# A change to a kernel

A Trainium2 kernel in raw Bass for eight cores. Each change is traced through the code before it is run; then its result is given, and at the end why.

## The inputs

From the reference program:

~~~python
kernel_name = 'mk_seq_preln_d1_jaxref_1024_a084f7'
def setup_inputs(seed: int = 0):
    np.random.seed(seed)
    _w = jnp.asarray
    def _L0_attn_setup():
        import jax, jax.numpy as jnp
        import numpy as np
        D_MODEL = 1024
        NUM_HEADS = 16
        OMEGA_0 = 30.0
        D_K = D_MODEL // NUM_HEADS
        def _siren_uniform(key, shape, fan_in, omega_0=OMEGA_0):
            bound = np.sqrt(6.0 / fan_in) / omega_0
            return jax.random.uniform(key, shape, minval=-bound, maxval=bound, dtype=jnp.float32)
        key = jax.random.key(seed)
        ks = jax.random.split(key, 9)
        B, S = (2, 2048)
        x = jax.random.normal(ks[0], (B, S, D_MODEL), dtype=jnp.float32)
        Wq = _siren_uniform(ks[1], (D_MODEL, D_MODEL), D_MODEL)
        bq = _siren_uniform(ks[2], (D_MODEL,), D_MODEL)
        Wk = _siren_uniform(ks[3], (D_MODEL, D_MODEL), D_MODEL)
        bk = _siren_uniform(ks[4], (D_MODEL,), D_MODEL)
        Wv = _siren_uniform(ks[5], (D_MODEL, D_MODEL), D_MODEL)
        bv = _siren_uniform(ks[6], (D_MODEL,), D_MODEL)
        Wo = _siren_uniform(ks[7], (D_MODEL, D_MODEL), D_MODEL)
        bo = _siren_uniform(ks[8], (D_MODEL,), D_MODEL)
        return {'x': x, 'Wq': Wq, 'bq': bq, 'Wk': Wk, 'bk': bk, 'Wv': Wv, 'bv': bv, 'Wo': Wo, 'bo': bo}
    _L0_attn_in = _L0_attn_setup()
    def _L0_ffn_setup():
        import jax, jax.numpy as jnp
        import numpy as np
        def _bitlinear(x, w_latent):
            scale = jax.lax.stop_gradient(jnp.clip(jnp.mean(jnp.abs(w_latent), axis=1, keepdims=True), 1e-05, None))
            tern = jnp.clip(jnp.round(w_latent / scale), -1.0, 1.0)
            w = w_latent + jax.lax.stop_gradient(tern - w_latent)
            return x @ (w * scale).T
        key = jax.random.key(seed)
        ks = jax.random.split(key, 6)
        dim, hidden, rank = (1024, 4096, 16)
        B, S = (4, 4096)
        x = jax.random.normal(ks[0], (B, S, dim), dtype=jnp.float32)
        w_fc = 0.02 * jax.random.normal(ks[1], (hidden, dim), dtype=jnp.float32)
        w_proj = 0.02 * jax.random.normal(ks[2], (dim, hidden), dtype=jnp.float32)
        u = 0.02 * jax.random.normal(ks[3], (hidden, rank), dtype=jnp.float32)
        v = 0.02 * jax.random.normal(ks[4], (rank, dim), dtype=jnp.float32)
        fast_b = jax.random.normal(ks[5], (rank, rank), dtype=jnp.float32)
        gate = jnp.float32(0.05)
        return {'x': x, 'fast_b': fast_b, 'w_fc': w_fc, 'w_proj': w_proj, 'u': u, 'v': v, 'gate': gate}
    _L0_ffn_in = _L0_ffn_setup()
    _d = {
        "L0_attn_x": _L0_attn_in["x"],
        "L0_attn_Wq": _L0_attn_in["Wq"],
        "L0_attn_bq": _L0_attn_in["bq"],
        "L0_attn_Wk": _L0_attn_in["Wk"],
        "L0_attn_bk": _L0_attn_in["bk"],
        "L0_attn_Wv": _L0_attn_in["Wv"],
        "L0_attn_bv": _L0_attn_in["bv"],
        "L0_attn_Wo": _L0_attn_in["Wo"],
        "L0_attn_bo": _L0_attn_in["bo"],
        "L0_ffn_fast_b": _L0_ffn_in["fast_b"],
        "L0_ffn_w_fc": _L0_ffn_in["w_fc"],
        "L0_ffn_w_proj": _L0_ffn_in["w_proj"],
        "L0_ffn_u": _L0_ffn_in["u"],
        "L0_ffn_v": _L0_ffn_in["v"],
        "L0_ffn_gate": _L0_ffn_in["gate"],
    }
    _x0 = _d["L0_attn_x"]
    _d["L0_attn_x"] = jax.random.normal(jax.random.fold_in(jax.random.key(seed), 1), (4, 4096, 1024), dtype=_x0.dtype)
    del _x0
    return _d
~~~

## The kernel

This version passes the check below. Parts that the changes do not touch are left out, as marked.

~~~python
import numpy as np
import concourse.bass as bass
import concourse.mybir as mybir
from concourse.bass_utils import run_bass_kernel_spmd
F32 = mybir.dt.float32
F16 = mybir.dt.float16
BF16 = mybir.dt.bfloat16
AF = mybir.ActivationFunctionType
ALU = mybir.AluOpType
AX = mybir.AxisListType
D, T, FF = 1024, 2048, 4096
ZS = 30.0 / 8.0
EPS = 1e-5
LAM = 65.0 * 65.0 / 64.0
CA = 64.0 / 65.0
LCA = 65.0
KF = 65.0 / 64.0
RND = 12582912.0
NG = 160
# ... lines 20 to 49 stand in the diff
def pj_wo(tt):
# ... lines 51 to 62 stand in the diff
    def din(name, shape):
        return nc.dram_tensor(name, shape, F32, kind="ExternalInput").ap()
    def dscr(name, shape, dt):
        return nc.dram_tensor(name, shape, dt, kind="Internal").ap()
    x_h = (din("x_own", [T, D]), din("x_oth", [T, D]))
    xT_h = (din("xT_own", [D, T]), din("xT_oth", [D, T]))
    wT_h = (din("wqT", [D, D]), din("wkT", [D, D]), din("wvT", [D, D]), din("woT", [D, D]))
    bq_h, bk_h = din("bq", [128, 8]), din("bk", [128, 8])
    bv_h, bo_h = din("bv", [128, D]), din("bo", [128, D])
    wfc_h, wfcT_h = din("wfc", [FF, D]), din("wfcT", [D, FF])
    wpj_h, wpjT_h = din("wproj", [D, FF]), din("wprojT", [FF, D])
    uT_h, v_h = din("uT4", [128, FF]), din("v", [16, D])
    fbT_h, gate_h = din("fbT", [16, 16]), din("gate", [128, 1])
    out_h = nc.dram_tensor("out", [T, D], F32, kind="ExternalOutput").ap()
# ... lines 77 to 81 left out
    tfc_d = dscr("tfc_d", [D, FF], BF16)
    u_d = dscr("u_d", [128, FF], BF16)
    x1_d = dscr("x1_d", [T, D], F32)
    x2_d = [dscr(f"x2_d{b}", [128, 8192], BF16) for b in range(2)]
    B0 = 16512
    def at(name, off, shape, dt):
        return nc.alloc_sbuf_tensor_at(name, shape, dt, offset=B0 + off).ap()
    def ring(name, off, n, cols, dt, size):
        return [at(f"{name}{i}", off + i * cols * size, [128, cols], dt) for i in range(n)]
# ... lines 91 to 97 stand in the diff
    TV = ring("TV", 178176, 2, 512, F32, 4)
    VHL = ring("VHL", 182272, 2, 2048, BF16, 2)
    TC = ring("TC", 190464, 2, 512, F32, 4)
    TO = ring("TO", 194560, 2, 512, BF16, 2)
# ... lines 102 to 108 stand in the diff
    BV = at("BV", 204800, [128, 1024], F32)
    KS = [at(f"KS{c}", 32768 + 8192 * c, [128, 2048], F16) for c in range(6)]
    VS = [at(f"VS{c}", 36864 + 8192 * c, [128, 2048], BF16) for c in range(6)]
    SIN = ring("SIN", 81920, 3, 3072, F32, 4)
    LO = ring("LO", 118784, 2, 3072, BF16, 2)
# ... lines 114 to 120 stand in the diff
    L2 = ring("L2_", 73728, 2, 1024, BF16, 2)
    BO = at("BO", 77824, [128, 1024], F32)
    X2T = ring("X2T", 110592, 2, 8192, BF16, 2)
    PW1 = ring("PW1_", 81920, 2, 512, F32, 4)
    PR1 = at("PR1", 86016, [128, 1024], F32)
    TFC = ring("TFC", 32768, 2, 4096, BF16, 2)
    PW2 = ring("PW2_", 0, 2, 512, F32, 4)
    PR2 = at("PR2", 4096, [128, 1024], F32)
    X1 = ring("X1_", 0, 2, 1024, F32, 4)
    SPJ = at("SPJ", 8192, [128, 1024], F32)
    RT = ring("RT", 12288, 3, 512, F32, 4)
    XVS = at("XVS", 18432, [128, 512], BF16)
    U = at("U", 20480, [128, FF], BF16)
    TPJ = (ring("TPJa", 28672, 2, 1024, BF16, 2) + ring("TPJb", 49152, 30, 1024, BF16, 2))
    R2 = at("R2", 143360, [128, 32768], BF16)
    pos = [208896]
    def small(name, cols, dt=F32, size=4):
        ap = at(name, pos[0], [128, cols], dt)
# ... lines 139 to 152 left out
    mv2 = at("mv2", pos[0], [128, 32], F32)
    sd2, rr2, nm2 = ring("st2_", pos[0] + 128, 3, 16, F32, 4)
# ... lines 155 to 165 left out
    def w_f32(i, dc, eh):
        c = dc * 1024 + eh * 512
        return W[i % 3][:, c:c + 512]
# ... lines 169 to 189 left out
        return R2[:, c:c + 512]
    def sin_hi(g, a, b):
        return SIN[g % 3].bitcast(BF16).rearrange("p (n two) -> p n two", two=2)[:, a:b, 1]
    def k_st(pc, kt, hh, half):
        c = hh * 1024 + kt % 8 * 128 + half * 64
        return KS[(4 * pc + kt // 8) % 6][:, c:c + 64]
    def v_st(pc, kt, hl, hh):
        c = kt % 8 * 256 + hl * 128 + hh * 64
# ... lines 198 to 209 stand in the diff
    s_w = [sem(f"s_w{i}") for i in range(2)]
    s_kv = [sem(f"s_kv{i}") for i in range(6)]
    s_q = [sem(f"s_q{i}") for i in range(2)]
    s_bo, s_u, s_spj = sem("s_bo"), sem("s_u"), sem("s_spj")
    s_xb = [sem(f"s_xb{i}") for i in range(3)]
    s_tfc = [sem(f"s_tfc{i}") for i in range(2)]
    s_x2ld = [sem(f"s_x2ld{i}") for i in range(2)]
    s_x1 = [sem(f"s_x1_{i}") for i in range(2)]
# ... lines 218 to 224 left out
    s_mm, s_qkt, s_qkh, s_hl = sem("s_mm"), sem("s_qkt"), sem("s_qkh"), sem("s_hl")
    s_vt, s_vhi, s_vlo = sem("s_vt"), sem("s_vhi"), sem("s_vlo")
    s_xtfree, s_mv, s_sd, s_st = sem("s_xtfree"), sem("s_mv"), sem("s_sd"), sem("s_st")
    s_xc, s_xn, s_xh, s_x2 = sem("s_xc"), sem("s_xn"), sem("s_xh"), sem("s_x2")
    s_wab, s_mx, s_mxp, s_wsc = sem("s_wab"), sem("s_mx"), sem("s_mxp"), sem("s_wsc")
# ... lines 230 to 232 left out
    s_absp, s_rp, s_tpk = sem("s_absp"), sem("s_rp"), sem("s_tpk")
    s_fvp, s_fv = sem("s_fvp"), sem("s_fv")
# ... lines 235 to 238 left out
    s_xn2, s_hi2, s_lo2 = sem("s_xn2"), sem("s_hi2"), sem("s_lo2")
    s_trh, s_trl, s_trhe, s_trle = sem("s_trh"), sem("s_trl"), sem("s_trhe"), sem("s_trle")
    s_xvp, s_xvh, s_xvs = sem("s_xvp"), sem("s_xvh"), sem("s_xvs")
    s_fc, s_rt, s_fcf = sem("s_fc"), sem("s_rt"), sem("s_fcf")
    s_r2hi, s_r2lo = sem("s_r2hi"), sem("s_r2lo")
    s_pj, s_pjf = sem("s_pj"), sem("s_pjf")
    with nc.Block() as block:
        @block.sync
# ... lines 247 to 257 stand in the diff
                    sp.wait_ge(s_x2, 4 * (q - 2))
# ... lines 259 to 278 stand in the diff
                else:
                    sp.wait_ge(s_tk, j - 1)
                k, i = j // 9, j % 9
                src = (wfcT_h[i * 128:(i + 1) * 128, k * 512:(k + 1) * 512] if i < 8
                       else uT_h[:, k * 512:(k + 1) * 512])
                sp.dma_start(out=TC[j % 2], in_=src).then_inc(s_w[j % 2], 16)
            def store_task(j):
# ... lines 286 to 290 left out
            def store_qk(g):
                b, kind, j = group(g)
                n = qk_before(g)
                sp.wait_ge(s_hl, n + 1)
                dst, c = (q_d, b * 512) if kind == "q" else (k_d, b * 512)
# ... lines 296 to 303 left out
            def load_q(u):
                if u >= 2:
                    sp.wait_ge(s_z, 32 * (u - 1))
                for part in range(2):
                    src = q_d[u // 4, :, part, (u % 4) * 512:(u % 4 + 1) * 512]
                    sp.dma_start(out=QS[u % 2][part * 64:(part + 1) * 64, :]
                                 .rearrange("p (h t) -> p h t", t=512),
                                 in_=src.rearrange("(h p) t -> p h t", p=64)).then_inc(s_q[u % 2], 16)
            def load_k(pc, p):
# ... lines 313 to 316 left out
                for part in range(2):
                    src = k_d[pc, :, part, p * 1024:(p + 1) * 1024]
                    sp.dma_start(out=KS[c % 6][part * 64:(part + 1) * 64, :]
                                 .rearrange("p (h t) -> p h t", t=1024),
                                 in_=src.rearrange("(h p) t -> p h t", p=64)).then_inc(s_kv[c % 6], 16)
            def load_v(pc, p):
                c = 4 * pc + p
                sp.dma_start(out=VS[c % 6], in_=v_d[pc, :, p * 8:(p + 1) * 8, :].rearrange("p k e -> p (k e)")
                             ).then_inc(s_kv[c % 6], 16)
            sp.dma_start(out=bqk[:, 0:8], in_=bq_h).then_inc(s_small, 16)
            sp.dma_start(out=bqk[:, 8:16], in_=bk_h).then_inc(s_small, 16)
            sp.dma_start(out=gate, in_=gate_h).then_inc(s_small, 16)
            sp.dma_start(out=fbT[0:16, :], in_=fbT_h).then_inc(s_small, 16)
            for t in range(4):
# ... lines 331 to 356 stand in the diff
                if 1 <= i <= NG and group(i - 1)[1] != "v":
                    store_qk(i - 1)
                if 2 <= i <= NG + 1 and group(i - 2)[1] == "v" and v_before(i - 2) % 2 == 1:
                    store_v(v_before(i - 2) // 2)
                for j in range(NT):
                    if i == task_slot(j) + 1:
                        store_task(j)
# ... lines 364 to 369 stand in the diff
                        sp.wait_ge(s_hlst[r], 512)
                    for r in range(2):
                        sp.wait_ge(s_vst[r], 16 * 14)
                    sp.wait_ge(s_x2, 64)
                    load_q(0)
                    for p in range(4):
                        load_k(0, p)
                        if p < 3:
                            load_v(0, p)
            for r in range(2):
                sp.wait_ge(s_vst[r], 256)
            load_v(0, 3)
            for r in range(2):
                sp.wait_ge(s_tst[r], 16 * 36)
# ... lines 384 to 403 stand in the diff
                        load_v(pc + 1, p)
                if qt == 0 and pc < 7:
# ... lines 406 to 412 stand in the diff
                                     allow_slow_non_contiguous=True).then_inc(s_rpst, 16)
            sp.wait_ge(s_rpst, 32)
            def load_pr(dst):
                sp.dma_start(out=dst, in_=rp_d.to_broadcast([128, 1024])).then_inc(s_pr, 16)
            def load_pj(j):
                f, e = PJ[j]
                if j >= 2:
                    sp.wait_ge(s_tpk, j - 1)
                buf = PW1 if j < 20 else PW2
                sp.dma_start(out=buf[j % 2], in_=wpjT_h[f * 128:(f + 1) * 128, e * 512:(e + 1) * 512]
                             ).then_inc(s_pw[j % 2], 16)
            def load_xb(tt):
# ... lines 425 to 427 left out
                sp.dma_start(out=XB[tt % 3], in_=x_h[0][tt * 128:(tt + 1) * 128, :]
# ... lines 429 to 499 left out
        def _(pe):
            def stats_rows(b):
                pe.wait_ge(s_st, b + 1)
                if b > 0:
                    pe.wait_ge(s_bc, b)
                for n in range(8):
                    last = pe.matmul(PS[6 + n // 4][:, (n % 4) * 128:(n % 4 + 1) * 128],
                                     lhsT=st[:, n:n + 1].to_broadcast([128, 128]), rhs=idnf,
                                     start=True, stop=True)
# ... lines 509 to 514 stand in the diff
                    pe.wait_ge(s_rb, 5)
                for n in range(2):
                    last = pe.matmul(PS[5][:, n * 128:(n + 1) * 128],
                                     lhsT=mx2[:, 2 * i + n:2 * i + n + 1].to_broadcast([128, 128]),
                                     rhs=idnf, start=True, stop=True)
                last.then_inc(s_mxp, 1)
# ... lines 521 to 527 stand in the diff
                    pe.wait_ge(s_wsc, 4)
                for n in range(4):
                    last = pe.matmul(PS[5][:, n * 128:(n + 1) * 128],
                                     lhsT=rfc[:, 4 * k + n:4 * k + n + 1].to_broadcast([128, 128]),
                                     rhs=idnf, start=True, stop=True)
                last.then_inc(s_rbp, 1)
# ... lines 534 to 550 stand in the diff
                    if g == rb_slot(k) + 2:
                        scale_rows(k)
                if g in MAXROWS:
                    max_rows(MAXROWS[g])
                if g >= 5:
                    if group(g - 5)[1] != "v":
                        pe.wait_ge(s_qkt, qk_before(g - 5) + 1)
# ... lines 558 to 564 stand in the diff
                    if b == 0 and kind == "v" and j < 2:
                        pe.wait_ge(s_wc, 32 + 8 * j + dc + 1)
                    if kind == "v":
                        tt, eh = j // 2, j % 2
                        x = slice(tt * 128, (tt + 1) * 128)
                        pe.matmul(PS[g % 5], lhsT=xp_h(b, dc)[:, x], rhs=w_h(2, dc, eh),
                                  start=(dc == 0), stop=False)
                        last = pe.matmul(PS[g % 5], lhsT=xp_2(b, dc)[:, x], rhs=w_l(2, dc, eh),
                                         start=False, stop=(dc == 7))
                    else:
                        i = 0 if kind == "q" else 1
# ... lines 576 to 580 left out
                last.then_inc(s_mm, 1)
            pe.wait_ge(s_qkt, SQK)
            pe.wait_ge(s_vt, SV)
            pe.wait_ge(s_fv, 1)
# ... lines 585 to 720 left out
                        for hl in range(2):
                            last = pe.matmul(PS[3 + n % 3], lhsT=r2(hl, f)[:, tt * 128:(tt + 1) * 128],
                                             rhs=TPJ[f][:, eh * 512:(eh + 1) * 512],
                                             start=(k == 0 and hl == 0), stop=(k == 31 and hl == 1))
                    last.then_inc(s_pj, 1)
        @block.vector
        def _(ve):
# ... lines 728 to 739 stand in the diff
                last = ve.bn_aggr(mv[:, 2 * t:2 * t + 2], bst[:, o:o + 12])
                if t == 3:
                    last.then_inc(s_mv, 1)
            def ln_rows(b):
                ve.wait_ge(s_sd, b + 1)
                if b > 0:
                    ve.wait_ge(s_bcp, b)
                ve.drain()
                ve.tensor_copy(out=st[:, 0:4], in_=mv.rearrange("p (t j) -> p t j", j=2)[:, :, 0])
                ve.reciprocal(st[:, 4:8], sd).then_inc(s_st, 1)
# ... lines 750 to 756 left out
            def ln_mul(b, dc):
                if b > 0:
                    ve.wait_ge(s_xc, 8 * (b - 1) + dc + 1)
                ve.tensor_tensor(xt(b, dc), xt(b, dc), BC[:, 512:1024], ALU.mult).then_inc(s_xn, 1)
            def ln_x2(b, dc):
                ve.wait_ge(s_xh, 8 * b + dc + 1)
                ve.scalar_tensor_tensor(xp_2(b, dc), xp_h(b, dc), -CA, xt(b, dc),
                                        ALU.mult, ALU.add).then_inc(s_x2, 1)
            def w_max3(p):
                ve.wait_ge(s_wl[3][p], 16)
                ve.tensor_reduce(mxp[:, 8 + p:9 + p], W[0][:, p * 2048:(p + 1) * 2048],
                                 AX.X, ALU.max, apply_absolute_value=True)
            def w_max_all(i):
                if i < 3:
                    ve.wait_ge(s_wab, 8 * i + 8)
                c, n = 8 * (i % 2), 8 if i < 3 else 4
                ve.drain()
                ve.tensor_reduce(mx2[:, 2 * i:2 * i + 1], mxp[:, c:c + n], AX.X, ALU.max)
                if i < 2:
                    if i == 0:
                        ve.wait_ge(s_small, 64)
                    last = ve.tensor_reduce(mx2[:, 2 * i + 1:2 * i + 2], bqk[:, 8 * i:8 * i + 8],
                                            AX.X, ALU.max, apply_absolute_value=True)
                elif i == 2:
                    ve.wait_ge(s_bv, 16)
                    last = ve.tensor_reduce(mx2[:, 5:6], BV, AX.X, ALU.max, apply_absolute_value=True)
                else:
                    last = ve.memset(mx2[:, 7:8], 0.0)
                last.then_inc(s_mx, 1)
            def w_scales(i):
# ... lines 787 to 816 left out
                last.then_inc(s_wsc, 1)
                ve.drain()
            def conv(c):
                i, eh, dc = c // 16, c % 16 // 8, c % 8
                w = TC[c % 2] if c < 48 else CT
                ve.wait_ge(s_t1, c + 1)
                ve.tensor_scalar(w_h(i, dc, eh), w, 1.0 / LAM, 0.0, ALU.mult, ALU.add)
                ve.drain()
                ve.scalar_tensor_tensor(w_l(i, dc, eh), w_h(i, dc, eh), -LCA, w,
                                        ALU.mult, ALU.add).then_inc(s_wc, 1)
            def fv_task():
# ... lines 828 to 836 left out
                ve.tensor_tensor(o3[:, :, 96:112], f3, o3[:, :, 0:16], ALU.subtract).then_inc(s_fv, 1)
# ... lines 838 to 845 left out
            def scales_pj():
                ve.wait_ge(s_absp, 32)
                ve.tensor_reduce(spj[:, 0:8], spj_p.rearrange("p (r c) -> p r c", c=4), AX.X, ALU.add)
                ve.drain()
                ve.tensor_scalar(spj[:, 0:8], spj[:, 0:8], 1e-5, 0.0, ALU.max, ALU.add)
                ve.drain()
                ve.reciprocal(spj[:, 8:16], spj[:, 0:8]).then_inc(s_rp, 1)
# ... lines 853 to 882 left out
            def qk_low(g):
                n = qk_before(g)
# ... lines 885 to 888 left out
            def evict_v(g):
                n = v_before(g)
                ve.wait_ge(s_mm, g + 1)
# ... lines 892 to 897 left out
            bn_tile(0, 0)
            bn_tile(0, 1)
            bn_tile(0, 2)
            bn_tile(0, 3)
            ln_rows(0)
            for dc in range(8):
                ln_center0(dc)
# ... lines 905 to 913 stand in the diff
                b, kind, j = group(i)
                if kind == "v":
# ... lines 916 to 936 stand in the diff
                        ln_x2(c, r - 6)
                    if 4 <= r <= 11:
                        ln_mul(c, r - 4)
                for k in range(8):
                    if i == sc_slot(k):
                        scales_fc(k)
                for j in range(NT):
# ... lines 944 to 952 left out
                ve.wait_ge(s_sin, min(3 * g + 3, 1024))
                if g >= 2:
                    ve.wait_ge(s_pv, 3 * g - 3)
                ve.tensor_tensor(LO[g % 2][:, 0:n], SIN[g % 3][:, 0:n], sin_hi(g, 0, n),
                                 ALU.subtract).then_inc(s_lo, 1)
            for g in range(342):
                lo(g)
# ... lines 960 to 967 stand in the diff
                    w = 2 * tt + eh
                    x = XB[tt % 3][:, eh * 512:(eh + 1) * 512]
                    ve.wait_ge(s_wo, w + 1)
                    if eh == 0:
                        ve.wait_ge(s_xbb, tt + 1)
                    ve.scalar_tensor_tensor(x, PS[w % 4], gam, x, ALU.mult, ALU.add).then_inc(s_wev, 1)
                ve.drain()
# ... lines 975 to 1039 left out
                    x = X1[tt % 2][:, eh * 512:(eh + 1) * 512]
                    ve.tensor_tensor(x, p, x, ALU.add).then_inc(s_pjf, 1)
        @block.scalar
        def _(ac):
            def ln_sqrt(b):
                ac.wait_ge(s_mv, b + 1)
                ac.activation(out=sd, in_=mv.rearrange("p (t j) -> p t j", j=2)[:, :, 1], func=AF.Sqrt,
                              bias=eps, scale=1.0).then_inc(s_sd, 1)
# ... lines 1048 to 1054 stand in the diff
                i, eh, dc = c // 16, c % 16 // 8, c % 8
                if c % 16 == 0:
                    ac.wait_ge(s_wsc, i + 1)
                if c >= 2:
                    ac.wait_ge(s_wc, c - 1 if c < 48 else c)
                ac.activation(out=TC[c % 2] if c < 48 else CT, in_=w_f32(i, dc, eh), func=AF.Identity,
                              scale=lom(i)).then_inc(s_t1, 1)
            def bc_rows(b):
                ac.wait_ge(s_bcp, b + 1)
                if b > 0:
                    ac.wait_ge(s_xn, 8 * b)
                ac.activation(out=BC, in_=PSA[:, 3072:4096], func=AF.Identity, scale=1.0).then_inc(s_bc, 1)
            def rb_rows(k):
                ac.wait_ge(s_rbp, k + 1)
                if k > 0:
                    ac.wait_ge(s_tk, 9 * k)
                ac.activation(out=RB, in_=PS[5], func=AF.Identity, scale=1.0).then_inc(s_rb, 1)
            def abs_sum(n):
                ac.wait_ge(s_nat, 16 * (n + 1))
# ... lines 1074 to 1081 stand in the diff
                n, w = qk_before(g), 0 if kind == "q" else 1
                ac.wait_ge(s_mm, g + 1)
                if n >= 2:
                    ac.wait_ge(s_hl, n - 1)
                ac.activation(out=TQ[n % 2], in_=PS[g % 5], func=AF.Identity,
                              bias=beta[:, 8 * w + j:8 * w + j + 1], scale=alpha(w)).then_inc(s_qkt, 1)
                if n >= 3:
                    ac.wait_ge(s_hlst[n % 3], 16 * (n // 3))
                ac.wait_ge(s_qkt, n + 1)
                ac.activation(out=HL[n % 3][:, 0:512], in_=TQ[n % 2], func=AF.Identity,
                              scale=1.0 / LAM if kind == "q" else 1.0).then_inc(s_qkh, 1)
            def v_high(n):
# ... lines 1094 to 1096 left out
                ac.activation(out=vhl(n // 2, n % 2, 0),
                              in_=TV[n % 2].rearrange("p (c e) -> p c e", e=128),
                              func=AF.Identity, scale=1.0).then_inc(s_vhi, 1)
            def w_abs(i, p):
                if p % 2 == 0:
                    ac.wait_ge(s_wl[i][p // 2], 16)
                if i == 2:
                    ac.wait_ge(s_mx, 1)
                if i > 0 or p > 0:
                    ac.wait_ge(s_wab, 8 * i + p)
                c = 8 * (i % 2) + p
                ac.activation(out=WAB, in_=W[i][:, p * 1024:(p + 1) * 1024], func=AF.Abs, scale=1.0,
                              accum_out=mxp[:, c:c + 1]).then_inc(s_wab, 1)
            ac.wait_ge(s_eps, 1)
            ac.activation(out=misc[:, 6:7], in_=eps, func=AF.Sqrt, scale=1.0)
            ln_sqrt(0)
            bc_rows(0)
            for dc in range(8):
                ln_h(0, dc)
                if dc >= 3:
# ... lines 1117 to 1123 stand in the diff
                if kind != "v":
# ... lines 1125 to 1136 stand in the diff
                    if r == 2:
                        bc_rows(c)
                    if 5 <= r <= 12:
                        ln_h(c, r - 5)
                for k in range(8):
                    if i == rb_slot(k):
                        rb_rows(k)
# ... lines 1144 to 1149 stand in the diff
                if u > 0:
                    ac.wait_ge(s_o, u)
                ac.activation(out=TA, in_=PS[6 + u % 2], func=AF.Identity,
                              scale=2.0 ** -12).then_inc(s_oev, 1)
                ac.wait_ge(s_oev, u + 1)
                ac.activation(out=o_t(pc, 0, qt * 512, 512), in_=TA, func=AF.Identity,
                              scale=1.0).then_inc(s_ohi, 1)
            v_high(63)
            for s in range(1024):
                ac.wait_ge(s_z, s + 1)
                if s >= 9 and s % 3 == 0:
                    ac.wait_ge(s_lo, s // 3 - 2)
# ... lines 1162 to 1169 stand in the diff
            def tr_hi(tt):
                slot = tt // 4 % 2
                x = slice((tt % 4) * 128, (tt % 4 + 1) * 128)
                ac.wait_ge(s_trh, tt + 1)
                if tt == 8 or tt == 12:
                    ac.wait_ge(s_x2st[slot], 16)
                o = X2T[slot][:, 0:4096].rearrange("p (c t) -> p c t", t=512)[:, :, x]
                ac.activation(out=o, in_=PS[4].bitcast(BF16).rearrange("p (c t) -> p c t", t=128),
                              func=AF.Identity, scale=1.0).then_inc(s_trhe, 1)
            for tt in range(16):
                x = slice(tt, tt + 1)
                ac.wait_ge(s_mv2, tt + 1)
                ac.activation(out=sd2[:, x], in_=mv2[:, 2 * tt + 1:2 * tt + 2], func=AF.Sqrt, bias=eps,
                              scale=1.0).then_inc(s_sd2, 1)
# ... lines 1184 to 1188 left out
                ac.activation(out=XN[tt % 2], in_=XB[tt % 3], func=AF.Identity, bias=nm2[:, x],
                              scale=rr2[:, x]).then_inc(s_xn2, 1)
# ... lines 1191 to 1193 left out
                ac.activation(out=H2[tt % 2], in_=XN[tt % 2], func=AF.Identity,
                              scale=1.0).then_inc(s_hi2, 1)
            tr_hi(13)
            def r2_hi(c):
                f = c % 32
                ac.wait_ge(s_fcf, c + 1)
                ac.activation(out=r2(0, f), in_=RT[c % 3], func=AF.Identity, scale=1.0).then_inc(s_r2hi, 1)
            for nb in range(4):
# ... lines 1202 to 1205 left out
                ac.activation(out=XVS[0:112, :], in_=PS[6][0:112, :], func=AF.Identity,
                              scale=1.0).then_inc(s_xvh, 1)
                for f in range(32):
# ... lines 1209 to 1212 left out
                    ac.activation(out=RT[c % 3], in_=PS[c % 3], func=AF.Relu,
                                  scale=sfc2[:, f:f + 1]).then_inc(s_rt, 1)
# ... lines 1215 to 1219 left out
        @block.gpsimd
        def _(gp):
            gp.wait_ge(s_ones, 1)
            gp.affine_select(idnf, ONES, [[1, 128]], ALU.is_equal, 0.0, channel_multiplier=-1)
            gp.drain()
            gp.tensor_copy(out=idn, in_=idnf).then_inc(s_idn, 1)
            def center(b, dc):
                q = 2 * b + dc // 4
# ... lines 1228 to 1236 stand in the diff
                if kind == "v":
                    n = v_before(i)
                    gp.wait_ge(s_vhi, n + 1)
                    gp.tensor_tensor(vhl(n // 2, n % 2, 1), TV[n % 2].rearrange("p (c e) -> p c e", e=128),
                                     vhl(n // 2, n % 2, 0), ALU.subtract).then_inc(s_vlo, 1)
            def lo2(tt):
                gp.wait_ge(s_hi2, tt + 1)
                if tt >= 2:
# ... lines 1245 to 1255 left out
def kernel(L0_attn_x, L0_attn_Wq, L0_attn_bq, L0_attn_Wk, L0_attn_bk, L0_attn_Wv,
# ... lines 1257 to 1266 left out
    uT4 = np.zeros((128, FF), dtype=np.float32)
# ... lines 1268 to 1280 left out
    for c in range(8):
# ... lines 1282 to 1286 left out
        in_maps.append(m)
# ... lines 1288 to 1293 left out
~~~

## The check

Each version is built for the chip and then run in the instruction-level simulator with its race detector on. The run must end, and the outputs must be finite and agree with the reference within bounds. A version can fail by a data race, a semaphore race, a deadlock, NaN or inf, wrong values, a read of memory that it has not written, or a refusal by the build. The simulator fills memory that was never written with NaN and refuses most reads of bytes that still belong to an earlier tile. The race detector takes semaphore waits and drains, with what follows from them, as order. Queue order serves between TensorE's matmuls and transposes, except in the row-tile case below; on another engine it does not order a compute instruction's write after an earlier compute instruction's read, whatever the distance. It also counts as data races, when nothing orders them, two engines on one PSUM bank and 32-partition quadrant, reads included; two matmuls from different row tiles of one tiling mode into one bank and quadrant; and two Pool instructions in which different Q7 cores both read or both write the same 16 partitions, the cores being counted from each operand's start partition. A wait on an engine's compute instruction covers its earlier compute instructions. Most reads of SBUF or PSUM bytes last written under another tensor's name are refused, padding included.

## Change 1, to the kernel above

~~~diff
--- before.py
+++ after.py
@@ -20,30 +20,30 @@
 NT = 72
 NP = 64
 SQK, SV = 96, 64
-def g0(b):
-    return 24 * b if b < 4 else 96 + 16 * (b - 4)
+GROUPS = [(b, kind, j) for kind, b in (("q", 0), ("q", 1), ("k", 0), ("v", 0), ("k", 1), ("v", 1))
+          for j in range(8)]
+GROUPS += [(b, kind, j) for b in range(2, 8) for kind in ("qkv" if b < 4 else "kv") for j in range(8)]
+VCOUNT = [sum(kind == "v" for b, kind, j in GROUPS[:g]) for g in range(NG + 1)]
+FIRST_OF = [[g for g in range(NG) if GROUPS[g][0] == b][0] for b in range(8)]
+END_OF = [[g for g in range(NG) if GROUPS[g][0] == b][-1] + 1 for b in range(8)]
 def group(g):
-    if g < 96:
-        b, r = g // 24, g % 24
-        return (b, "q", r) if r < 8 else (b, "k", r - 8) if r < 16 else (b, "v", r - 16)
-    b, r = 4 + (g - 96) // 16, (g - 96) % 16
-    return (b, "k", r) if r < 8 else (b, "v", r - 8)
+    return GROUPS[g]
 def qk_before(g):
-    if g < 96:
-        return 16 * (g // 24) + min(g % 24, 16)
-    return 64 + 8 * ((g - 96) // 16) + min((g - 96) % 16, 8)
+    return g - VCOUNT[g]
 def v_before(g):
-    return g - qk_before(g)
+    return VCOUNT[g]
 def ln_slot(b):
-    return 9 if b == 1 else g0(b - 1) - 3
+    return 29 if b == 2 else FIRST_OF[b - 1] - 3
 def nat_slot(n):
-    return 11 + 4 * n
+    return 17 + 15 * n // 4
+def natp_slot(n):
+    return nat_slot(n) + 2
 def sc_slot(k):
     return nat_slot(4 * k + 3) + 1
 def rb_slot(k):
-    return 28 + 16 * k
+    return 33 + 15 * k
 def task_slot(j):
-    return 29 + 16 * (j // 9) + 16 * (j % 9) // 9
+    return 34 + 15 * (j // 9) + 15 * (j % 9) // 9
 PJ = [(f, e) for f in range(31, 21, -1) for e in range(2)]
 PJ += [(f, e) for f in (0, 1, 18, 19, 20, 21, 16, 17, *range(2, 16)) for e in range(2)]
 FIRST = [*range(22, 30), *(f for f, e in PJ[20:] if e == 0), 30, 31]
@@ -51,12 +51,15 @@
     return 20 * tt // 16
 def pj_fc(f):
     return 20 + 44 * f // 32
-CONV = {0: (8, 12), 1: (12, 16), 5: (16, 20), 6: (20, 24)}
-CONV.update({7 + q: (24 + 3 * q, 27 + 3 * q) for q in range(8)})
-CONV.update({100 + 3 * q: (48 + q, 49 + q) for q in range(16)})
-WABS = {1: (1, 0), 2: (1, 1), 4: (2, 0), 5: (2, 1)}
-WSC = {4: 1, 7: 2, 97: 3}
-MAXROWS = {5: 1, 8: 2, 101: 3}
+CONV = {0: [8, 9, 10, 11], 1: [12, 13, 14, 15]}
+for q in range(32):
+    CONV.setdefault(8 + 3 * q // 7, []).append(16 + q)
+for q in range(16):
+    CONV[105 + 3 * q] = [48 + q]
+WABS = {1: (1, 0), 2: (1, 2), 3: (1, 4), 4: (1, 6), 6: (2, 0), 7: (2, 2), 8: (2, 4), 9: (2, 6)}
+WALL = {5: 1, 10: 2, 100: 3}
+MAXROWS = {10: 1, 15: 2, 107: 3}
+WSC = {7: 1, 13: 2, 104: 3}
 ORDER = (2, 3, 0, 1)
 def build_nc():
     nc = bass.Bass("TRN2", target_bir_lowering=False)
@@ -91,7 +94,8 @@
     W = ring("W", 0, 3, 8192, F32, 4)
     XP = ring("XP", 98304, 2, 8192, F16, 2)
     XT = ring("XT", 131072, 3, 2048, F32, 4)
-    XTOK = ring("XTOK", 155648, 2, 1024, F32, 4)
+    XTOK = at("XTOK", 155648, [128, 1024], F32)
+    NATP = at("NATP", 159744, [128, 1024], F32)
     BC = at("BC", 163840, [128, 1024], F32)
     TQ = ring("TQ", 167936, 2, 512, F32, 4)
     HL = ring("HL", 172032, 3, 1024, F16, 2)
@@ -102,7 +106,7 @@
     WAB = at("WAB", 194560, [128, 1024], BF16)
     RB = at("RB", 196608, [128, 512], F32)
     CT = at("CT", 198656, [128, 512], F32)
-    XTOK0 = ring("XTOK0_", 65536, 2, 1024, F32, 4)
+    XTOK0 = ring("XTOK0_", 65536, 7, 1024, F32, 4)
     NAT = at("NAT", 200704, [128, 1024], F32)
     FT = at("FT", 196608, [128, 128], F32)
     ONES = at("ONES", 182272, [128, 128], F32)
@@ -114,7 +118,6 @@
     QS = ring("QS", 131072, 2, 1024, F16, 2)
     TA = at("TA", 135168, [128, 512], F32)
     O = at("O", 143360, [128, 32768], F16)
-    NATP = ring("NATP", 200704, 2, 1024, F32, 4)
     XB = ring("XB", 49152, 3, 1024, F32, 4)
     XN = ring("XN", 61440, 2, 1024, F32, 4)
     H2 = ring("H2_", 69632, 2, 1024, BF16, 2)
@@ -198,12 +201,11 @@
         return VS[(4 * pc + kt // 8) % 6][:, c:c + 64]
     sem = nc.alloc_semaphore
     s_small, s_bv, s_v = sem("s_small"), sem("s_bv"), sem("s_v")
-    s_xtok = [sem(f"s_xtok{i}") for i in range(2)]
-    s_xtok0 = [sem(f"s_xtok0_{i}") for i in range(2)]
+    s_xtok, s_xtok0 = sem("s_xtok"), [sem(f"s_xtok0_{i}") for i in range(7)]
     s_xT = [sem(f"s_xT{i}") for i in range(3)]
     s_wl = [[sem(f"s_wl{i}_{p}") for p in range(4)] for i in range(4)]
     s_nat, s_rpst = sem("s_nat"), sem("s_rpst")
-    s_natp = [sem(f"s_natp{i}") for i in range(2)]
+    s_natp = sem("s_natp")
     s_rbp, s_rb = sem("s_rbp"), sem("s_rb")
     s_pw = [sem(f"s_pw{i}") for i in range(2)]
     s_pr = sem("s_pr")
@@ -247,11 +249,14 @@
         def _(sp):
             def load_xtok(b, t):
                 n = 4 * b + t
-                if n >= 4:
-                    sp.wait_ge(s_xtfree, n - 1)
                 r = (b % 4) * 512 + t * 128
-                buf, done = (XTOK0, s_xtok0) if n in (2, 3) else (XTOK, s_xtok)
-                sp.dma_start(out=buf[n % 2], in_=x_h[b // 4][r:r + 128, :]).then_inc(done[n % 2], 16)
+                if 1 <= n < 8:
+                    buf, done = XTOK0[n - 1], s_xtok0[n - 1]
+                else:
+                    buf, done = XTOK, s_xtok
+                    if n >= 8:
+                        sp.wait_ge(s_xtfree, n)
+                sp.dma_start(out=buf, in_=x_h[b // 4][r:r + 128, :]).then_inc(done, 16)
             def load_xT(b, hf):
                 q = 2 * b + hf
                 if q >= 3:
@@ -259,20 +264,23 @@
                 src = xT_h[b // 4][hf * 512:(hf + 1) * 512, (b % 4) * 512:(b % 4 + 1) * 512]
                 sp.dma_start(out=XT[q % 3].rearrange("p (c t) -> p c t", t=512),
                              in_=src.rearrange("(c p) t -> p c t", p=128)).then_inc(s_xT[q % 3], 16)
-            def load_w(i):
-                if i == 2:
-                    sp.wait_ge(s_xtfree, 4)
-                for p in range(4):
-                    src = wT_h[i][p * 256:(p + 1) * 256, :]
-                    sp.dma_start(out=W[i % 3][:, p * 2048:(p + 1) * 2048]
-                                 .rearrange("p (c e) -> p c e", e=1024),
-                                 in_=src.rearrange("(c p) e -> p c e", p=128)).then_inc(s_wl[i][p], 16)
+            def load_w(i, p):
+                src = wT_h[i][p * 256:(p + 1) * 256, :]
+                sp.dma_start(out=W[i % 3][:, p * 2048:(p + 1) * 2048]
+                             .rearrange("p (c e) -> p c e", e=1024),
+                             in_=src.rearrange("(c p) e -> p c e", p=128)).then_inc(s_wl[i][p], 16)
             def load_nat(n):
                 if n == 0:
                     sp.wait_ge(s_fvp, 1)
                 else:
                     sp.wait_ge(s_abs, n)
                 sp.dma_start(out=NAT, in_=wfc_h[n * 128:(n + 1) * 128, :]).then_inc(s_nat, 16)
+            def load_natp(n):
+                if n > 0:
+                    sp.wait_ge(s_absp, n)
+                r, c = n // 4, n % 4
+                sp.dma_start(out=NATP, in_=wpj_h[r * 128:(r + 1) * 128, c * 1024:(c + 1) * 1024]
+                             ).then_inc(s_natp, 16)
             def load_task(j):
                 if j < 2:
                     sp.wait_ge(s_wc, 47 + j)
@@ -331,26 +339,33 @@
                 load_xtok(0, t)
             load_xT(0, 0)
             load_xT(0, 1)
-            load_w(0)
+            for p in range(4):
+                load_w(0, p)
+            for t in range(4):
+                load_xtok(1, t)
+            load_xT(1, 0)
             sp.dma_start(out=BV, in_=bv_h).then_inc(s_bv, 16)
             sp.dma_start(out=NAT[0:16, :], in_=v_h).then_inc(s_v, 16)
-            load_w(1)
-            load_w(2)
+            load_xT(1, 1)
+            for p in range(4):
+                load_w(1, p)
+            sp.wait_ge(s_xtfree, 8)
+            for p in range(4):
+                load_w(2, p)
             for i in range(NG + 4):
-                for b in range(1, 8):
+                for b in range(2, 8):
                     s0 = ln_slot(b)
-                    if i == max(s0 - 12, 0):
-                        load_xtok(b, 0)
-                        load_xtok(b, 1)
+                    for t in range(4):
+                        if i == s0 - 16 + 3 * t:
+                            load_xtok(b, t)
                     if i == s0 - 6:
-                        load_xtok(b, 2)
-                        load_xtok(b, 3)
                         load_xT(b, 0)
                     if i == s0 - 5:
                         load_xT(b, 1)
-                if i == 82:
-                    sp.wait_ge(s_mm, 80)
-                    load_w(3)
+                for p in range(4):
+                    if i == 82 + 4 * p:
+                        sp.wait_ge(s_mm, 80)
+                        load_w(3, p)
                 for j in range(NT):
                     if i == task_slot(j) - 2:
                         load_task(j)
@@ -364,6 +379,8 @@
                 for n in range(32):
                     if i == nat_slot(n) - 3:
                         load_nat(n)
+                    if i == natp_slot(n) - 3:
+                        load_natp(n)
                 if i == 154:
                     sp.wait_ge(s_mm, 152)
                     for r in range(3):
@@ -384,20 +401,11 @@
             sp.wait_ge(s_abs, 32)
             sp.wait_ge(s_wc, 64)
             sp.wait_ge(s_mm, NG)
-            def load_natp(n):
-                if n >= 2:
-                    sp.wait_ge(s_absp, n - 1)
-                r, c = n // 4, n % 4
-                sp.dma_start(out=NATP[n % 2], in_=wpj_h[r * 128:(r + 1) * 128, c * 1024:(c + 1) * 1024]
-                             ).then_inc(s_natp[n % 2], 16)
             load_q(1)
             for u in range(32):
                 pc, qt = u // 4, u % 4
                 if 1 <= u < 31:
                     load_q(u + 1)
-                if u < 16:
-                    load_natp(2 * u)
-                    load_natp(2 * u + 1)
                 if qt == 3 and pc < 7:
                     for p in (2, 3):
                         load_k(pc + 1, p)
@@ -406,7 +414,7 @@
                     for p in (0, 1):
                         load_k(pc + 1, p)
                         load_v(pc + 1, p)
-                if u == 17:
+                if u == 1:
                     sp.wait_ge(s_rp, 1)
                     for src, dst in ((spj[:, 0:8], spj_d), (spj[:, 8:16], rp_d)):
                         sp.dma_start(out=dst.rearrange("o (c p) -> p (o c)", p=128), in_=src,
@@ -509,6 +517,8 @@
                 last.then_inc(s_bcp, 1)
             def max_rows(i):
                 pe.wait_ge(s_mx, i + 1)
+                if i == 1:
+                    pe.wait_ge(s_fv, 1)
                 if i == 2:
                     pe.wait_ge(s_wsc, 2)
                 if i == 3:
@@ -521,7 +531,7 @@
             def scale_rows(k):
                 pe.wait_ge(s_rs, k + 1)
                 if k == 0:
-                    pe.wait_ge(s_fv, 1)
+                    pe.wait_ge(s_wsc, 3)
                 else:
                     pe.wait_ge(s_rb, k)
                 if k == 5:
@@ -534,17 +544,18 @@
             pe.wait_ge(s_idn, 1)
             stats_rows(0)
             max_rows(0)
+            stats_rows(1)
             for g in range(NG):
                 b, kind, j = group(g)
-                if g == 10:
+                if g == 3:
                     pe.wait_ge(s_v, 16)
-                    pe.wait_ge(s_wsc, 3)
+                    pe.wait_ge(s_wsc, 1)
                     for dc in range(8):
                         last = pe.matmul(PS[5][:, dc * 16:(dc + 1) * 16],
                                          lhsT=NAT[0:16, dc * 128:(dc + 1) * 128],
                                          rhs=fbT[0:16, :], start=True, stop=True)
                     last.then_inc(s_fvp, 1)
-                for c in range(1, 8):
+                for c in range(2, 8):
                     if g == ln_slot(c) + 3:
                         stats_rows(c)
                 for k in range(8):
@@ -558,7 +569,7 @@
                     else:
                         pe.wait_ge(s_vt, v_before(g - 5) + 1)
                 for dc in range(8):
-                    if g == g0(b):
+                    if g == FIRST_OF[b]:
                         pe.wait_ge(s_x2, 8 * b + dc + 1)
                     if b == 0 and kind != "v" and j % 4 == 0:
                         pe.wait_ge(s_wc, (0 if kind == "q" else 16) + 2 * j + dc + 1)
@@ -728,12 +739,12 @@
             def bn_tile(b, t):
                 n = 4 * b + t
                 o = (t % 2) * 12
-                if n in (2, 3):
-                    x = XTOK0[n % 2]
-                    ve.wait_ge(s_xtok0[n % 2], 16)
+                if 1 <= n < 8:
+                    x = XTOK0[n - 1]
+                    ve.wait_ge(s_xtok0[n - 1], 16)
                 else:
-                    x = XTOK[n % 2]
-                    ve.wait_ge(s_xtok[n % 2], 16 * (n // 2 + (1 if n < 2 else 0)))
+                    x = XTOK
+                    ve.wait_ge(s_xtok, 16 * (1 if n == 0 else n - 6))
                 ve.bn_stats(bst[:, o:o + 6], x[:, 0:512])
                 ve.bn_stats(bst[:, o + 6:o + 12], x[:, 512:1024]).then_inc(s_xtfree, 1)
                 ve.drain()
@@ -905,9 +916,12 @@
                 ln_mul(0, dc)
                 if dc > 0:
                     ln_x2(0, dc - 1)
+            ln_x2(0, 7)
+            for t in range(4):
+                bn_tile(1, t)
             w_max_all(0)
-            ln_x2(0, 7)
             w_scales(0)
+            ln_rows(1)
             for c in range(8):
                 conv(c)
             for i in range(NG):
@@ -916,21 +930,28 @@
                     evict_v(i)
                 if i > 0 and group(i - 1)[1] != "v":
                     qk_low(i - 1)
-                for c in range(*CONV.get(i, (0, 0))):
+                for c in CONV.get(i, ()):
                     conv(c)
                 if i in WSC:
                     w_scales(WSC[i])
-                if 86 <= i < 90:
-                    w_max3(i - 86)
-                if i in (2, 5, 90):
-                    w_max_all({2: 1, 5: 2, 90: 3}[i])
-                if i == 12:
+                if i == 3:
                     fv_task()
-                for c in range(1, 8):
+                if i % 4 == 3 and 87 <= i < 103:
+                    w_max3((i - 87) // 4)
+                if i in WALL:
+                    w_max_all(WALL[i])
+                if i < 4:
+                    ln_mul(1, 2 * i)
+                    ln_mul(1, 2 * i + 1)
+                if 2 <= i < 6:
+                    ln_x2(1, 2 * i - 4)
+                    ln_x2(1, 2 * i - 3)
+                if i == 158:
+                    scales_pj()
+                for c in range(2, 8):
                     r = i - ln_slot(c)
-                    if r in (-8, -5):
-                        bn_tile(c, 2 * (r + 8) // 3)
-                        bn_tile(c, 2 * (r + 8) // 3 + 1)
+                    if r in (-14, -11, -8, -5):
+                        bn_tile(c, (r + 14) // 3)
                     if r == -3:
                         ln_rows(c)
                     if 6 <= r <= 13:
@@ -960,8 +981,6 @@
                 for s in range(3 * g, 3 * g + 3):
                     if s % 32 == 16 and s > 32:
                         o_lo(s // 32 - 1)
-                if g == 176:
-                    scales_pj()
             o_lo(31)
             def wo_evict(tt):
                 for eh in range(2):
@@ -1048,7 +1067,7 @@
             def ln_h(b, dc):
                 ac.wait_ge(s_xn, 8 * b + dc + 1)
                 if dc == 0 and b >= 2:
-                    ac.wait_ge(s_mm, g0(b - 1))
+                    ac.wait_ge(s_mm, END_OF[b - 2])
                 ac.activation(out=xp_h(b, dc), in_=xt(b, dc), func=AF.Identity,
                               scale=1.0).then_inc(s_xh, 1)
             def conv(c):
@@ -1074,8 +1093,8 @@
                 ac.activation(out=NAT, in_=NAT, func=AF.Abs, scale=1.0 / D,
                               accum_out=sfc_m[:, n:n + 1]).then_inc(s_abs, 1)
             def abs_sum_p(n):
-                ac.wait_ge(s_natp[n % 2], 16 * (n // 2 + 1))
-                ac.activation(out=NATP[n % 2], in_=NATP[n % 2], func=AF.Abs, scale=1.0 / FF,
+                ac.wait_ge(s_natp, 16 * (n + 1))
+                ac.activation(out=NATP, in_=NATP, func=AF.Abs, scale=1.0 / FF,
                               accum_out=spj_p[:, n:n + 1]).then_inc(s_absp, 1)
             def evict_qk(g):
                 kind, j = group(g)[1:]
@@ -1117,7 +1136,11 @@
                     w_abs(0, dc - 3)
             for p in range(5, 8):
                 w_abs(0, p)
-            for c in range(8):
+            ln_sqrt(1)
+            for c in range(4):
+                conv(c)
+            bc_rows(1)
+            for c in range(4, 8):
                 conv(c)
             for i in range(NG):
                 b, kind, j = group(i)
@@ -1125,12 +1148,15 @@
                     evict_qk(i)
                 if i > 0 and group(i - 1)[1] == "v":
                     v_high(v_before(i - 1))
-                for p in range(8):
-                    if i in WABS and p // 4 == WABS[i][1]:
-                        w_abs(WABS[i][0], p)
-                for c in range(*CONV.get(i, (0, 0))):
+                if i in WABS:
+                    w_abs(WABS[i][0], WABS[i][1])
+                    w_abs(WABS[i][0], WABS[i][1] + 1)
+                if 1 <= i < 5:
+                    ln_h(1, 2 * i - 2)
+                    ln_h(1, 2 * i - 1)
+                for c in CONV.get(i, ()):
                     conv(c)
-                for c in range(1, 8):
+                for c in range(2, 8):
                     r = i - ln_slot(c)
                     if r == -4:
                         ln_sqrt(c)
@@ -1144,6 +1170,8 @@
                 for n in range(32):
                     if i == nat_slot(n):
                         abs_sum(n)
+                    if i == natp_slot(n):
+                        abs_sum_p(n)
             def o_hi(u):
                 pc, qt = u // 4, u % 4
                 ac.wait_ge(s_pv, 32 * (u + 1))
@@ -1162,8 +1190,6 @@
                 ac.activation(out=SIN[s // 3 % 3][:, (s % 3) * 1024:(s % 3 + 1) * 1024],
                               in_=PSA[:, (s % 3) * 1024:(s % 3 + 1) * 1024], func=AF.Sin,
                               scale=zsc).then_inc(s_sin, 1)
-                if s < 512 and s % 16 == 12:
-                    abs_sum_p(s // 16)
                 if s % 32 == 13 and s > 32:
                     o_hi(s // 32 - 1)
             o_hi(31)
@@ -1228,9 +1254,11 @@
                 gp.wait_ge(s_bc, b + 1)
                 gp.wait_ge(s_xT[q % 3], 16 * (q // 3 + 1))
                 gp.tensor_tensor(xt(b, dc), xt(b, dc), BC[:, 0:512], ALU.subtract).then_inc(s_xc, 1)
+            for dc in range(8):
+                center(1, dc)
             for i in range(NG):
                 b, kind, j = group(i)
-                for c in range(1, 8):
+                for c in range(2, 8):
                     r = i - ln_slot(c)
                     if 3 <= r <= 10:
                         center(c, r - 3)
~~~

### Trace

1. The diff, in order:
 - Group order becomes the list `GROUPS` (q0 q1 k0 v0 k1 v1, then b=2..7). `VCOUNT`, `FIRST_OF` and `END_OF` replace `g0`; the slot functions move.
 - `CONV`, `WABS`, `WALL`, `MAXROWS` and `WSC` are rescheduled.
 - `XTOK` becomes one buffer, `NATP` one buffer at 159744, `XTOK0` seven buffers at 65536. `s_xtok` and `s_natp` become single; `s_xtok0` becomes seven.
 - SP: block 1's inputs load early, `load_w` is per piece, `load_natp` moves into the group loop, the `s_rp` wait moves to u=1.
 - PE: `stats_rows(1)` before the loop, the `s_fvp` matmuls (PS[5]) at g=3, new PS[5] waits.
 - Vector, Scalar, Pool: block 1's layer norm leaves the `ln_slot` scheme; `abs_sum_p` and `scales_pj` move into the group loop.

2. Group table. 6·8 + 2·24 + 4·16 = 160, equal to `NG`; v groups 64, others 96, matching `SV` and `SQK`. `FIRST_OF` = 0, 8, 48, 72, 96, 112, 128, 144. `END_OF[0]`=32, `END_OF[1]`=48, `END_OF[2]`=72. Within each kind, b still rises, so v index n still means block n//8. Whether a left-out line still names `g0` cannot be seen; every printed use is replaced.

3. Space. `XTOK0` spans 65536 to 94208, inside `W[2]` (65536 to 98304). `XTOK` ends at 159744, `NATP` at 163840, where `BC` starts. No overlap among live buffers.

4. Does `load_w(2, p)` overwrite `XTOK0` too early? SP first does `sp.wait_ge(s_xtfree, 8)`. `bn_tile` increments on its second `bn_stats`, once per tile n=0..7, so 8 means all seven buffers are read. Vector runs `bn_tile(1, t)` before `w_max_all(0)`, with no need of W1 or W2. The DMAs rewrite all 32 KiB under W's name.

5. Single `XTOK`. n=0 gives `s_xtok` 16; n=8 waits `s_xtfree` 8 and Vector expects 16·(8−6)=32; n=31 expects 400, the 25th load. One DMA is in flight at a time, so no partial count can mislead. For b=2, loads at 13, 16, 19, 22 meet tiles at 15, 18, 21, 24.

6. Prologue for cycles. Vector: block 0's layer norm, `bn_tile(1,*)`, `w_max_all(0)`, `w_scales(0)`, `ln_rows(1)`, convs 0–7. Scalar: `w_abs(0,*)`, `ln_sqrt(1)`, convs 0–3, `bc_rows(1)`, convs 4–7. PE: `stats_rows(0)`, `max_rows(0)`, `stats_rows(1)`. `ln_sqrt(1)` needs `s_mv` 2, already issued before Vector waits on `s_mxp`; Vector's `ln_rows(1)` needs `s_sd` 2, issued before Scalar waits on `s_wsc`. Scalar conv(2) needs Vector conv(0), which follows `ln_rows(1)`. `bc_rows(1)` needs `s_bcp` 2, which needs `s_st` 2. SP's `load_xT(1,1)` needs only `s_x2` 4. No cycle.

7. Are `mv`, `st`, `sd` and `BC` reused safely? `bn_tile` drains before `bn_aggr`, and Vector had waited `s_sd` 1. `ln_rows(1)` waits `s_bcp` 1 before rewriting `st`. `ln_sqrt(1)` waits `s_mv` 2, later on Vector than the reciprocal of `sd`. `bc_rows(1)` waits `s_xn` 8, after every block-0 read of `BC`. All four are ordered.

8. Block 1 in the loop. `ln_mul(1,·)` at Vector i=0..3, `ln_h` at Scalar i=1..4, `ln_x2` at Vector i=2..5. PE first needs `s_x2` 16 at g=8. Pool's `center(1,dc)` waits `s_bc` 2 and the `s_xT` counts. XT[0] is reloaded only after `s_x2` 4.

9. PS[5] owners: `max_rows(0)`, read by `w_scales(0)`; the g=3 matmuls wait `s_wsc` 1; `max_rows(1)` at 10 waits `s_fv` 1; `max_rows(2)` at 15 waits `s_wsc` 2; `scale_rows(0)` at 35 waits `s_wsc` 3; `max_rows(3)` at 107 waits `s_rb` 5, and `scale_rows(5)` at 110 has its own wait on `s_wsc` 4. The Trainium skill's PSUM page makes two engines in one bank and quadrant an error, reads included; each handover here has a semaphore. `FT` shares bytes with `RB`, but `rb_rows(0)` follows PE's `s_fv` wait through `s_rbp`. The body of `fv_task` is partly left out.

10. Waits ahead of the slot. Vector at i=7 waits for `s_mxp` 2 from PE at g=10, which needs evictions through group 4 and `s_mx` 2 from Vector i=5. That in turn needs `s_wab` 16 from Scalar i=1..4. At i=13 it needs PE g=15, hence evictions through 9 and `s_mx` 3 from i=10. At i=104 it needs PE g=107, evictions through 101. Scalar may evict group n with `s_hl` n−1, which `qk_low(i-1)` supplies before `w_scales`. No cycle.

11. Convs. c=16 falls at slot 8, after WSC 7; c=32 at 8+48//7=14, after WSC 13; c=47 at 21. PE's k0 at g=16 needs `s_wc` 24 (slot 11), g=20 needs 32 (slot 14), v0 at 24 needs 48. Wo: pieces loaded from slots 82, 86, 90, 94 after `s_mm` 80, and the last q group is 79. `w_max3` runs at 87, 91, 95, 99, the maximum at 100, conv 48 at 105.

12. XP reuse. `ln_h(2,0)` at slot 34 waits `s_mm` 32, the end of v0; `ln_h(3,0)` at 50 waits 48; `ln_h(4,0)` at 74 waits 72. The interleaving makes `END_OF[b - 2]` the right bound.

13. Tasks and absolute sums. `nat_slot`: 17, 20, 24, 28, 32, …, 133. A gap of three makes SP at slot i wait for Scalar's slot i. Could Scalar need a later SP action? `evict_qk` needs the store from three qk groups back; `rb_rows(1)` at 48 needs task 8 (slot 47, loaded at 45) and PE g=50. All lie earlier in SP's order. `scales_fc` at 29, 44, …, 134 precede `scale_rows` at 35, 50, …, 140. The last task is at 152, its store at 153.

14. `NATP`. Load n waits `s_absp` n, so the in-place activation has ended before the next DMA. The last sum is at slot 135; `scales_pj` at 158 waits `s_absp` 32 and precedes the final `evict_v`. PE waits `s_vt, SV` before attention, so `O` writes over these bytes follow through `s_pv`. SP's `s_rp` wait at u=1 is satisfied early.

15. Weighing. No fault was found on the printed lines. The riskiest access is the W2 load over the widened `XTOK0`, closed by `sp.wait_ge(s_xtfree, 8)`; next is the PS[5] handover, closed by `pe.wait_ge(s_fv, 1)`. The forecast is a pass, with left-out users of moved names as the remaining doubt.

Verdict before the run: it passes the check (chance of passing: 82 in 100).

### Result

The version passed the check. It also gave the right result on a Trainium2 chip.

## Why change 1 passed

A near version deadlocked:

~~~text
DeadlockException: Deadlock detected!
simulate(): machine quiescent with 5 timeline(s) still parked — deadlock:
  Core 0: ACT waits for DVE, DVE waits for ACT.
  Core 0: ACT is stuck at I-27199 (EventSemaphore, just before kernel.py:1081): s_wc (Sem197) is 30 and must be >= 31. DVE I-23132 (TensorScalarPtr, kernel.py:838) would add 1, but comes 3 instructions after I-23129, where DVE is stuck; 33 more instructions would add to it.
[cut]
~~~

From that version to this one:

~~~diff
--- before.py
+++ after.py
@@ -53,8 +53,6 @@
     return 20 + 44 * f // 32
 CONV = {0: [8, 9, 10, 11], 1: [12, 13, 14, 15]}
-for q in range(8):
-    CONV[8 + q] = [16 + 2 * q, 17 + 2 * q]
-for q in range(8):
-    CONV[14 + q] = CONV.get(14 + q, []) + [32 + 2 * q, 33 + 2 * q]
+for q in range(32):
+    CONV.setdefault(8 + 3 * q // 7, []).append(16 + q)
 for q in range(16):
     CONV[105 + 3 * q] = [48 + q]
~~~

`conv(c)` takes its place from the running counts. On Scalar it waits `ac.wait_ge(s_wc, c - 1 if c < 48 else c)`, and on Vector `ve.wait_ge(s_t1, c + 1)`. Both rules stand in the code: convs must run in ascending c on both engines, with none skipped.

The passing `CONV.setdefault(8 + 3 * q // 7, []).append(16 + q)` gives that. Slots rise with q from 8 to 21, and each list is ascending; slot 14 holds 30, 31, 32. Conv 16 (slot 8) follows `WSC` 7, and conv 32 (slot 14) follows `WSC` 13.

The near version gave slot 14 convs 28, 29, 32, 33 and left 30 and 31 to slot 15. After conv 29 `s_wc` is 30. Scalar's conv(32) then needs 31, the message's pair of numbers. Vector's next conv in slot 14 is conv(32) too, which waits for `s_t1` 33, while Scalar has issued only 30. The blamed `TensorScalarPtr` coming 3 instructions after the stuck one fits conv's wait, `tensor_scalar`, drain, `scalar_tensor_tensor`. 30 + 1 + 33 = 64, the number of convs. Each engine waits for the other, so a chip would likely hang as well; that is not run.

The trace in hindsight. Step 11 came nearest: it computed the conv slots (8, 14, 21) and set them against `WSC` and PE's needs, but did not test that c rises without a skip, the property that the near version broke. Step 15 named the W2 load as riskiest; that load is sound, yet the near run failed elsewhere.

One false number, in step 11: "v0 at 24 needs 48". With `32 + 8 * j + dc + 1`, group 24 needs 40, and group 25 needs 48. Conv 47 at slot 21 covers both.

Steps 9 and 10 leaned on left-out bodies (`w_scales`, `fv_task`, `qk_low`). The result settles the doubt about left-out users of moved names.

To carry over. When a schedule table of count-waiting tasks is rewritten, list the tasks in issue order across slots and check that the index rises by one each time: here each `conv(c)` waits for a count derived from c, so running past convs put off to a later slot, as 30 and 31 were, can leave both engines waiting for each other.
